# A change to a kernel

A Trainium2 kernel in raw Bass. Each change is traced through the code before it is run; then its result is given, and at the end why.

## The inputs

From the reference program:

~~~python
kernel_name = 'mk_flamingo_gated_d2_seqx_r4_fdd3f1'
~~~

The reference program's inputs, by name, type and shape:

~~~text
x: float32 [32, 128, 256]
ctx_1024: float32 [32, 128, 256]
mask_BxS2_ik0: int32 [32, 128]
g_xattn: float32 [2]
g_ffn: float32 [2]
L0_xattn_Wq: float32 [256, 256]
L0_xattn_bq: float32 [256]
L0_xattn_Wk: float32 [256, 256]
L0_xattn_bk: float32 [256]
L0_xattn_Wv: float32 [256, 256]
L0_xattn_bv: float32 [256]
L0_xattn_Wo: float32 [256, 256]
L0_xattn_bo: float32 [256]
L0_ffn_Wr: float32 [256, 8]
L0_ffn_br: float32 [8]
L0_ffn_W_up: float32 [4, 256, 682]
L0_ffn_b_up: float32 [4, 682]
L0_ffn_W_down: float32 [8, 682, 256]
L0_ffn_b_down: float32 [8, 256]
L1_xattn_w_sim: float32 [768]
L1_xattn_b_sim: float32 [1]
L1_xattn_W_qv: float32 [1024, 256]
L1_xattn_b_qv: float32 [256]
L1_ffn_wg: float32 [256, 8]
L1_ffn_W: float32 [8, 256, 256]
L1_ffn_b: float32 [8, 256]
~~~

## The kernel

This version passes the check below. Parts that the changes do not touch are left out, as marked.

~~~python
import numpy as np
import concourse.bass as bass
from concourse import mybir
from contextlib import ExitStack
F32 = mybir.dt.float32
BF16 = mybir.dt.bfloat16
I32 = mybir.dt.int32
ALU = mybir.AluOpType
ACT = mybir.ActivationFunctionType
AX = mybir.AxisListType
REDUCE_MAX = bass.bass_isa.ReduceOp.max
P = 128
BATCHES, SEQ, D = 32, 128, 256
TOKENS = BATCHES * SEQ
# ... lines 15 to 17 left out
HALVES = D // P
HEADS, HD = 16, 16
EXPERTS = 8
TILES = TOKENS // P
SLOTW = 32
WIDE = D + EXPERTS
CAP = TOKENS // EXPERTS
# ... lines 25 to 28 left out
class Semaphores:
    def __init__(self, nc):
        self.nc, self.made = nc, []
    def __enter__(self):
        return self
    def new(self, name):
        self.made.append(self.nc.alloc_semaphore(name))
        return self.made[-1]
    def __exit__(self, *exc):
        if exc[0] is None:
            self.nc.clear_and_free_semaphores(self.made)
            self.nc.all_engine_barrier()
# ... lines 41 to 60 left out
def steps(engine, emit, tail):
    for k in range(4):
        emit(Step(0, k))
    with engine.Fori(1, TILES // 4 - 1) as base:
        for k in range(4):
            emit(Step(base, k))
    for k in range(4 + tail):
        emit(Step(TILES // 4 - 1, k))
# ... lines 69 to 73 left out
TOK_T = TOKENS // P
def front(nc, S, T):
# ... lines 76 to 78 left out
    with ExitStack() as ctx:
        sb = lambda n, s, d=F32: ctx.enter_context(nc.sbuf_tensor(n, s, d))
        two = lambda n, s, d=F32: [sb(f"{n}{i}", s, d) for i in range(2)]
        sem = ctx.enter_context(Semaphores(nc)).new
        ident, ident_b, x1 = S["ident"], S["ident_b"], S["x1"]
# ... lines 84 to 92 left out
        c_in, xn = two("c_in", [P, QUAD, D]), two("xn", [P, QUAD, D])
# ... lines 94 to 97 left out
        v_all = sb("v_all", [P, TILES, D])
# ... lines 99 to 106 left out
        attn, attnT = sb("attn", [P, D]), sb("attnT", [P, HALVES, P])
        vareps1 = two("b_vareps", [P, QUAD])
        stats1 = two("b_stats", [P, 6])
        ps = [ctx.enter_context(nc.psum_tensor(f"pb{i}", [P, 512], F32)) for i in range(8)]
        ps_s, ps_st, ps_ctx, ps_ctxT = ps[0:2], ps[2:4], ps[4], ps[5]
        ps_aT, ps_nmT = ps[6][:, 0:D], ps[6][0:2 * HEADS, D:D + P // 2].bitcast(BF16)
        ps_o = ps[7][:, 0:WIDE]
        ps_xq, ps_v, ps_ck = ps[2:4], ps[4:6], ps[6:8]
        ps_lgT, ps_lg = ps[0][:, 0:P], ps[1][:, 0:P]
        ps_mid, ps_key, ps_ext = ps[1][:, 0:EXPERTS], ps[1][:, 0:2 * BATCHES], ps[1][:, 0:3 * EXPERTS]
        mask_in, gates_in, made, tanh_s, chain, added_s, mask_out, key_ps, key_s = (sem("pa_" + n) for n in (
            "mask_in", "gates_in", "made", "tanh", "chain", "added", "mask_out", "key_ps", "key"))
        wk_in, wq_in, wv_in, wr_in, wo_in, filled_s = (sem("pa_" + n) for n in ("wk", "wq", "wv", "wr", "wo", "filled"))
        x_in_s, c_in_s = [sem(f"pa_x{i}") for i in range(4)], [sem(f"pa_c{i}") for i in range(2)]
        spread_s, cT_out = sem("pa_spread"), [sem(f"pa_cT_out{i}") for i in range(2)]
        (stats_s, mom0_s, ve_s, rstd_s, std_s, xn_s, ct_ps, xt_ps, ct_s, xt_s, k_ps, q_ps, v_ps, hik_s, hiq_s, lok_s, loq_s, v_s,
         mid_ps, mid_s, lgT_ps, lgT_s, lg_ps, lg_s, many_s, ext_ps, ext_s, thbo_s) = (sem("pa_" + n) for n in (
            "stats", "mom0", "ve", "rstd", "std", "xn", "ct_ps", "xt_ps", "ct", "xt", "k_ps", "q_ps", "v_ps", "hik", "hiq", "lok",
            "loq", "v", "mid_ps", "mid", "lgT_ps", "lgT", "lg_ps", "lg", "many", "ext_ps", "ext", "thbo"))
        k_out, q_out = ([sem(f"pa_{n}_out{i}") for i in range(2)] for n in ("k", "q"))
        ones_in = sem("pb_ones")
        ve1_s, rstd1_s = sem("pb_ve"), sem("pb_rstd")
# ... lines 129 to 137 stand in the diff
        is_tile = lambda t: 0 <= t < TILES
        END = TILES + 3
        of_tile = lambda t: slice(t % QUAD * P, (t % QUAD + 1) * P)
        of_quad = lambda q: slice(q * QUAD, (q + 1) * QUAD)
        dma16 = lambda q: 16 * (q // 2 + 1)
        def rows_of(stack, t, h, n):
            base = h // PAIRS * HALF
            return stack[t // QUAD % 3][base:base + n, h % PAIRS, of_tile(t)]
        @block.sync
        def _(sp):
# ... lines 148 to 155 left out
            def load_x(q):
                sp.dma_start(x1[:, of_quad(q), 0:D], x_t[:, of_quad(q), :]).then_inc(x_in_s[q % 4], 16)
# ... lines 158 to 180 left out
            def load_keys(q, half):
# ... lines 182 to 188 left out
                sp.dma_start(ks[q % 3][at + 3 * HD:at + ROWS, :, :], T["mask_row"][q * QT:(q + 1) * QT].unsqueeze(0).unsqueeze(0).broadcast_to(
# ... lines 190 to 241 left out
            for s in range(0, END):
# ... lines 243 to 250 left out
                        sp.dma_start(qs[2][r:r + 1, :, :], qs[0][r:r + 1, :, :]).then_inc(ones_in, 16)
                        sp.dma_start(ks[2][r + 1:r + 3, :, :], ks[0][r + 1:r + 3, :, :]).then_inc(ones_in, 16)
                q = s // QUAD + 2
                if q < QUADS:
                    if s % QUAD in (0, 2):
                        load_queries(q, s % QUAD // 2)
                    if s % QUAD in (1, 3):
                        load_keys(q, s % QUAD // 2)
                t = s - 2
                if is_tile(t) and t % 2:
# ... lines 261 to 267 stand in the diff
        def _(pool):
            G = nc.gpsimd
            G.memset(ident[:], 0.0).then_inc(made, 1)
            G.memset(ident_b[:], 0.0).then_inc(made, 1)
            G.memset(S["minus_half"][:], -0.5).then_inc(made, 1)
            G.memset(S["eps"][:], LN_EPS).then_inc(made, 1)
            pool.wait_ge(made, 4)
            for m in (ident, ident_b):
                G.affine_select(out=m[:], in_=m[:], compare_op=ALU.not_equal, fill=1.0, base=0,
                                pattern=[[-1, P]], channel_multiplier=1).then_inc(made, 1)
# ... lines 278 to 285 left out
            def deviations(q):
# ... lines 287 to 292 left out
                if q >= 2:
                    pool.wait_ge(xn_s, q - 1)
# ... lines 295 to 299 left out
            def widen(t):
# ... lines 301 to 303 left out
                G.tensor_tensor(v_wide[t % 2][:, :, 0:HD], v_all[:, t, :].rearrange("p (h d) -> p h d", h=HEADS),
                                S["zero"][:, 0:D].rearrange("p (h d) -> p h d", h=HEADS), ALU.add).then_inc(vw_s, 1)
# ... lines 306 to 313 left out
            def add_bias(t):
                pool.wait_ge(lg_s, t // QUAD + 1)
                pool.wait_ge(xn_s, t // QUAD + 1)
                G.tensor_tensor(x1[:, t, :], x1[:, t, :], bo[:], ALU.add).then_inc(xb_s, 1)
            def deviations1(q):
                pool.wait_ge(mom_s, (q + 1) * QUAD)
# ... lines 320 to 347 left out
        def _(dve):
# ... lines 349 to 373 left out
            def statistics(q):
# ... lines 375 to 377 left out
                for t in range(QUAD):
                    V.bn_stats(stats[:, t, :], x1[:, q * QUAD + t, 0:D]).then_inc(stats_s, 1)
                settle(nc, S, dve, stats_s, QUAD * (q + 1))
                if q >= 2:
                    dve.wait_ge(xn_s, q - 1)
# ... lines 383 to 386 left out
            def norm(q):
                dve.wait_ge(rstd_s, q + 1)
                dve.wait_ge(mom0_s, q + 1)
                if q >= 2:
                    dve.wait_ge(xt_ps, q - 1)
                for t in range(QUAD):
                    ins = V.tensor_scalar(xn[q % 2][:, t, :], x1[:, q * QUAD + t, 0:D], moments[q % 2][:, t, 0:1], rstd[q % 2][:, t:t + 1],
                                          ALU.subtract, ALU.mult)
                ins.then_inc(xn_s, 1)
# ... lines 396 to 400 left out
            def x_logits(q):
                dve.wait_ge(lg_ps, q + 1)
                dve.wait_ge(std_s, q + 1)
                V.tensor_tensor(x1[:, of_quad(q), D:WIDE], ps_lg.rearrange("p (t c) -> p t c", c=SLOTW)[:, :, 0:EXPERTS],
                                std[q % 2][:].unsqueeze(2).broadcast_to([P, QUAD, EXPERTS]), ALU.mult).then_inc(lg_s, 1)
            def values(q, j):
                dve.wait_ge(v_ps, 2 * q + j + 1)
                V.tensor_tensor(v_all[:, q * QUAD + 2 * j:q * QUAD + 2 * j + 2, :], ps_v[j][:].rearrange("p (a d) -> p a d", a=2),
                                bias_v[:].unsqueeze(1).broadcast_to([P, 2, D]), ALU.add).then_inc(v_s, 1)
# ... lines 410 to 417 left out
            def normalise(t):
# ... lines 419 to 424 left out
                if t >= 1:
                    dve.wait_ge(aT_ps, t)
                V.tensor_tensor(attn[:].rearrange("p (h d) -> p h d", h=HEADS), heads[:, :, 0:HD],
                                inv_sum[:].unsqueeze(2).broadcast_to([P, HEADS, HD]), ALU.mult).then_inc(attn_s, 1)
            def residual(t):
                dve.wait_ge(o_ps, t + 1)
                dve.wait_ge(xb_s, t + 1)
                V.scalar_tensor_tensor(x1[:, t, :], ps_o, S["tanh_g"][:, 0:1], x1[:, t, :], ALU.mult, ALU.add).then_inc(x1_s, 1)
            def statistics1(t):
                dve.wait_ge(x1_s, t + 1)
                if t >= 2:
                    dve.wait_ge(mom_s, t - 1)
                V.bn_stats(stats1[t % 2][:], x1[:, t, 0:D]).then_inc(st1_s, 1)
            def moments1(t):
                dve.wait_ge(st1_s, t + 1)
                V.bn_aggr(S["moments"][:, t, :], stats1[t % 2][:]).then_inc(mom_s, 1)
# ... lines 441 to 446 left out
            for q in range(QUADS - 1):
# ... lines 448 to 454 left out
                if q == 1:
                    key_columns()
                    dve.wait_ge(wo_in, 80)
                    V.tensor_copy(bo_many[:], bo_col[:].unsqueeze(2).broadcast_to([P, HALVES, P])).then_inc(many_s, 1)
# ... lines 459 to 500 left out
        def _(act):
            A = nc.scalar
            def turned_keys(q):
# ... lines 504 to 507 left out
                for h in range(HALVES):
                    A.activation(cT[q % 2][:, h, :], ps_ck[h][:], ACT.Copy).then_inc(ct_s, 1)
            def turned_queries(q):
# ... lines 511 to 513 left out
                for h in range(HALVES):
                    A.activation(xT[q % 2][:, h, :], ps_xq[h][:], ACT.Copy).then_inc(xt_s, 1)
            def high_parts(q, j, h):
# ... lines 517 to 520 left out
                A.activation(parts[q % 2][:, j, h, 0, :], bank[h][:], ACT.Identity, bias=bias_qk[:, j, h:h + 1]).then_inc(hi_s, 1)
            def logits_turned(q):
# ... lines 523 to 525 left out
                A.activation(lgT[:], ps_lgT, ACT.Copy).then_inc(lgT_s, 1)
            def max_out(t):
# ... lines 528 to 530 left out
                A.activation(nmT[t % 2][:], ps_nmT, ACT.Copy).then_inc(nmT_s, 1)
            def exponentials(t, u):
# ... lines 533 to 535 left out
                for b in range(2):
                    A.activation(probs[2 * u + b][:], ps_st[b][:].rearrange("p (h q) -> p h q", h=4), ACT.Exp,
                                 bias=key_cols[:, 1, t:t + 1], scale=key_cols[:, 0, t:t + 1]).then_inc(exp_s, 1)
# ... lines 539 to 564 left out
            for s in range(0, END):
                t = s - 1
                if is_tile(t):
# ... lines 568 to 570 left out
                    A.activation(ctxT[:], ps_ctx[:], ACT.Copy).then_inc(ctxT_s, 1)
# ... lines 572 to 578 left out
                if is_tile(t):
                    act.wait_ge(aT_ps, t + 1)
                    if t >= 1:
                        act.wait_ge(o_ps, t)
                    A.activation(attnT[:], ps_aT.rearrange("p (h t) -> p h t", h=HALVES), ACT.Copy).then_inc(aT_s, 1)
# ... lines 584 to 799 left out
    def __init__(self, on_sync, on_gpsimd, on_scalar, on_vector, on_tensor, first_weights=None, clear_slots=None, small_loads=None, bulk_loads=None,
                 tables_on_gpsimd=None, tables_on_vector=None, tables_on_tensor=None, idx_s=None, rows_out=None, cleared_s=None, found_a=None,
                 added=None, all_added=None, sent_s=None, stored_s=None):
        self.on_sync, self.on_gpsimd, self.on_scalar, self.on_vector, self.on_tensor = on_sync, on_gpsimd, on_scalar, on_vector, on_tensor
        self.first_weights, self.clear_slots, self.small_loads, self.bulk_loads = first_weights, clear_slots, small_loads, bulk_loads
        self.tables_on_gpsimd, self.tables_on_vector, self.tables_on_tensor = tables_on_gpsimd, tables_on_vector, tables_on_tensor
        self.idx_s, self.rows_out, self.cleared_s, self.found_a = idx_s, rows_out, cleared_s, found_a
        self.added, self.all_added, self.sent_s, self.stored_s = added, all_added, sent_s, stored_s
def route_stage(nc, S, T, sem, sb, ps):
    E, TT, N = EXPERTS, TOK_T, EXPERTS * TOK_T
# ... lines 810 to 836 left out
    place_i, place, place_half = sb("place_i", [P, CAP // P], I32), sb("place", [P, CAP // P]), sb("place_half", [P, CAP // P])
# ... lines 838 to 853 left out
    cleared_s, reach_s, sel_s = sem("pc_cleared"), sem("pc_reach"), sem("pc_sel")
    moves_s, split_s, base_s, cnta_s, end_s, ways_s = (sem("pc_" + n) for n in ("moves", "split", "base", "cnta", "end", "ways"))
    candidates = lambda i: i + 4 if i < HIGH else i + 7
    shift_s, lg_s, idx_s = (sem("pc_" + n) for n in ("shift", "lg", "idx"))
# ... lines 858 to 862 left out
    def clear_slots(sp):
        sp.dma_start(T["slots"].rearrange("(t p) d -> p t d", p=P),
                     S["zero"][:].unsqueeze(1).broadcast_to([P, TOKENS // P, ROW1])).then_inc(cleared_s, 16)
    def on_gpsimd(pool):
# ... lines 867 to 875 left out
        for c in range(3):
            nc.gpsimd.memset(limit[:, c:c + 1], (CAP - 0.5, CAP - 0.5, 2.0 * CAP - TOKENS - 1.0)[c]).then_inc(ways_s, 1)
# ... lines 878 to 889 left out
    def on_scalar(act):
# ... lines 891 to 893 left out
        nc.scalar.activation(keys[:], ps_k[:, 0:2 * P], ACT.Copy).then_inc(key_s, 1)
# ... lines 895 to 905 left out
        nc.scalar.activation(riseT[:], ps_rise[:, 0:2 * P].rearrange("p (g k) -> p g k", g=2), ACT.Copy).then_inc(riseT_s, 1)
# ... lines 907 to 914 left out
    def on_vector(dve):
        V = nc.vector
        V.tensor_tensor(logits[:], S["x1"][:, :, D:WIDE], affine[:, :, 0:1].broadcast_to([P, TT, E]), ALU.mult).then_inc(lg_s, 1)
        dve.wait_ge(lg_s, 1)
        V.tensor_tensor(logits[:], logits[:], S["br"][:].unsqueeze(1).broadcast_to([P, TT, E]), ALU.add).then_inc(lg_s, 1)
# ... lines 920 to 924 left out
        V.tensor_tensor(ex[:], lg, tmax[:].unsqueeze(2).broadcast_to([P, TT, E]), ALU.subtract).then_inc(sub_s, 1)
# ... lines 926 to 930 left out
        V.tensor_tensor(score[:], ex[:], tsum[:].unsqueeze(2).broadcast_to([P, TT, E]), ALU.mult).then_inc(sc_s, 1)
# ... lines 932 to 938 left out
        V.tensor_copy(place[:], place_i[:]).then_inc(bit_s, 1)
        dve.wait_ge(bit_s, 6)
        V.tensor_scalar(place_half[:], place[:], 0.5, None, ALU.add).then_inc(bit_s, 1)
        dve.wait_ge(ways_s, 11)
        V.tensor_tensor(moves[:], bit_f[:].unsqueeze(2).unsqueeze(3).broadcast_to([P, ROUNDS, 2, 4]),
                        ways[:].unsqueeze(1).broadcast_to([P, ROUNDS, 2, 4]), ALU.mult).then_inc(moves_s, 1)
# ... lines 945 to 986 left out
        V.tensor_scalar(part[:], high[:], found[:], float(1 << 2 * LOW), ALU.subtract, ALU.mult).then_inc(split_s, 1)
# ... lines 988 to 1002 left out
        V.tensor_copy(thr_row[:], thr[0:E, :].bitcast(F32).broadcast_to([E, P])).then_inc(row_s, 1)
# ... lines 1004 to 1022 left out
        V.tensor_tensor(rank[:], rank[:], n_above[:].unsqueeze(2).broadcast_to([P, E, TT]), ALU.add).then_inc(rank_s, 1)
# ... lines 1024 to 1044 left out
        V.tensor_tensor(behind[:], scan[:].unsqueeze(2).broadcast_to([P, E, CAP // P, TT]),
                        place[:].unsqueeze(1).unsqueeze(3).broadcast_to([P, E, CAP // P, TT]), ALU.is_le).then_inc(tiles_s, 1)
# ... lines 1047 to 1058 left out
        V.tensor_scalar(tiles[:], tiles[:], float(P), None, ALU.mult).then_inc(tiles_s, 1)
# ... lines 1060 to 1063 left out
        V.tensor_tensor(S["idx"][:], tiles[:], inside[:], ALU.add).then_inc(idx_s, 1)
    def on_tensor(pe):
        pe.wait_ge(sc_s, 1)
        for j in range(2):
            ins = nc.tensor.transpose(ps_k[:, j * P:(j + 1) * P], score[:, j * SEG:(j + 1) * SEG, :].rearrange("p t e -> p (t e)"),
                                      S["ident"][:])
        ins.then_inc(keyT_s, 1)
        pe.wait_ge(bit_s, 6)
        for i in range(ROUNDS):
            pe.wait_ge(cnta_s, i + 1)
            pe.wait_ge(cnt_s, 2 * i + 2)
            if i >= 1:
                pe.wait_ge(reach_s, i)
            nc.tensor.matmul(ps_n[:, 0:3], same[:], count[i % 2][:], start=True, stop=True).then_inc(tot_s, 1)
        pe.wait_ge(row_s, 1)
        nc.tensor.transpose(ps_t[:, 0:E], thr_row[:], S["ident"][0:E, 0:E]).then_inc(thrT_s, 1)
        pe.wait_ge(cmp_s, 2)
        pe.wait_ge(tab_s, 5)
        pe.wait_ge(thrb_s, 1)
        flat = lambda m: m[:].rearrange("p e t -> p (e t)")
        nc.tensor.matmul(ps_t[:, N:2 * N], S["ones_b"][:], flat(above), start=True, stop=True)
        running_count(nc, flat(equal), S["before"], S["ones_b"], ps_c).then_inc(cnt1_s, 1)
        pe.wait_ge(ch_s, 1)
        pe.wait_ge(sel_s, 2)
        running_count(nc, flat(chosen), upto, S["ones_b"], ps_i).then_inc(cnt2_s, 1)
        halves = lambda m, g: m[:, 4 * g:4 * g + 4, :].rearrange("p e t -> p (e t)")
        pe.wait_ge(start_s, 1)
        for g in range(2):
            ins = nc.tensor.transpose(ps_start[:, g * P:(g + 1) * P], halves(start, g), S["ident"][:])
        ins.then_inc(startT_ps, 1)
        pe.wait_ge(rise_s, 2)
        for g in range(2):
            ins = nc.tensor.transpose(ps_rise[:, g * P:(g + 1) * P], halves(rise, g), S["ident"][:])
        ins.then_inc(riseT_ps, 1)
        pe.wait_ge(riseT_s, 1)
        for g in range(2):
            pe.wait_ge(step_s, g + 1)
            for c in range(CAP // P):
                for e in range(4 * g, 4 * g + 4):
                    rows = slice(e % 4 * TT, (e % 4 + 1) * TT)
                    ins = nc.tensor.matmul(ps[e][:, c * P:(c + 1) * P], reach[rows, g, c * P:(c + 1) * P], riseT[rows, g, :],
                                           start=True, stop=True)
            ins.then_inc(look_ps, 4)
    return Stage(on_sync, on_gpsimd, on_scalar, on_vector, on_tensor, clear_slots=clear_slots, idx_s=idx_s, rows_out=out_s, cleared_s=cleared_s, found_a=found_a)
def expert_choice_stage(nc, S, T, sem, sb, ps, route):
    MT = -(-FFN // P)
    LAST = FFN - (MT - 1) * P
    ST = CAP // P
    two = lambda n, s, d=F32: [sb(f"{n}{i}", s, d) for i in range(2)]
    ident = S["ident"]
    rows, gate = two("rows", [P, ST, ROW0]), two("gate", [P, ST])
    xg, gT = two("xg", [P, ST, D]), two("gT", [P, HALVES, CAP])
    w_up, b_up, w_dn = S["w_up"], S["b_up"], S["w_dn"]
    mid = [[sb(f"mid{i}_{m}", [P, CAP if m < MT - 1 else CAP // 2]) for m in range(MT)] for i in range(2)]
    y = two("y", [P, ST, D])
    ps_t, ps_y, ps_u = ps[0:2], ps[2:4], ps[4:8]
    rows_in = [[sem(f"pd_rows{i}_{c}") for c in range(ST)] for i in range(2)]
    up_in, b_in, dn_in = ([sem(f"pd_{n}{i}") for i in range(2)] for n in ("up", "b_in", "dn"))
    xg_s = sem("pd_xg")
    added, one_s, t_ps, gT_s, gate_s, u_ps, mid_s, y_ps, y_s = (sem("pd_" + n) for n in (
        "added", "one", "t_ps", "gT", "gate", "u_ps", "mid", "y_ps", "y"))
# ... lines 1125 to 1141 left out
    def expert(sp, e):
        i = e % 2
        if e >= 2:
            sp.wait_ge(y_ps, (e - 1) * ST)
# ... lines 1146 to 1163 left out
    def on_gpsimd(pool):
        def gather(e):
            if e >= 2:
                pool.wait_ge(xg_s, (e - 1) * ST)
                pool.wait_ge(gate_s, e - 1)
            for c in range(ST):
                pool.indirect_dma_start(
                    out=rows[e % 2][:, c, :], out_offset=None, in_=T["rows0"],
                    in_offset=bass.IndirectOffsetOnAxis(ap=S["idx"][:, e, c:c + 1], axis=0)).then_inc(rows_in[e % 2][c], 16)
        def add(e):
            for j, c in enumerate(ORDER):
                pool.wait_ge(y_s, e * ST + j + 1)
                if e and j == 0:
                    pool.wait_ge(added, e * 16 * ST)
                pool.indirect_dma_start(
                    out=T["resid"], out_offset=bass.IndirectOffsetOnAxis(ap=S["idx"][:, e, c:c + 1], axis=0),
# ... lines 1180 to 1185 stand in the diff
            if e + 2 < EXPERTS:
                gather(e + 2)
            add(e)
    def on_vector(dve):
        for i in range(2):
            nc.vector.memset(mid[i][MT - 1][:], 1.0).then_inc(one_s, 1)
        def normalise(e):
            i = e % 2
            if e >= 2:
                dve.wait_ge(t_ps, e - 1)
            for c in range(ST):
                dve.wait_ge(rows_in[i][c], 16 * (e // 2 + 1))
                nc.vector.tensor_scalar(xg[i][:, c, :], rows[i][:, c, 0:D], rows[i][:, c, WIDE:WIDE + 1], rows[i][:, c, WIDE + 1:WIDE + 2],
                                        ALU.mult, ALU.add).then_inc(xg_s, 1)
        def prepare(e):
            i = e % 2
            dve.wait_ge(t_ps, e + 1)
# ... lines 1203 to 1205 left out
            if e >= 2:
                dve.wait_ge(y_s, (e - 1) * ST)
            nc.vector.tensor_scalar(gate[i][:], rows[i][:, :, D + e], S["tanh_g"][:, 2:3], None, ALU.mult).then_inc(gate_s, 1)
# ... lines 1209 to 1211 left out
        for e in range(EXPERTS):
# ... lines 1213 to 1217 left out
            for j, c in enumerate(ORDER):
                dve.wait_ge(y_ps, e * ST + j + 1)
                if e >= 2 and j == 0:
                    dve.wait_ge(added, (e - 1) * 16 * ST)
                nc.vector.tensor_scalar(y[e % 2][:, c, :], here(c), gate[e % 2][:, c:c + 1], None, ALU.mult).then_inc(y_s, 1)
    def on_scalar(act):
        act.wait_ge(one_s, 2)
        for e in range(EXPERTS):
            i = e % 2
            act.wait_ge(t_ps, e + 1)
            if e >= 2:
                act.wait_ge(u_ps, (e - 1) * MT)
            nc.scalar.activation(gT[i][:, 0, :], ps_t[0][:], ACT.Copy).then_inc(gT_s, 1)
            act.wait_ge(b_in[e // 2 % 2], 48 * (e // 4 + 1))
            for m in range(MT):
                n, k = width(m), e * MT + m
                act.wait_ge(u_ps, k + 1)
                if e >= 2 and m == 0:
                    act.wait_ge(y_ps, (e - 1) * ST)
                if m < MT - 1:
                    nc.scalar.activation(mid[i][m][:], ps_u[k % 4][:], ACT.Silu, bias=b_up[e // 2 % 2][:, m:m + 1]).then_inc(mid_s, 1)
                else:
                    for c in (0, 2):
                        at = half_of(c, n)
                        nc.scalar.activation(mid[i][m][at, :], ps_u[k % 4][at, 0:CAP // 2], ACT.Silu,
                                             bias=b_up[e // 2 % 2][at, m:m + 1]).then_inc(mid_s, 1)
    def on_tensor(pe):
        def turn(e):
            if e >= 1:
                pe.wait_ge(gT_s, e * 2)
            if e >= 2:
                pe.wait_ge(y_s, (e - 1) * ST)
            for c in range(ST):
                pe.wait_ge(xg_s, e * ST + c + 1)
                for h in range(HALVES):
                    ins = nc.tensor.transpose(ps_t[h][:, c * P:(c + 1) * P], xg[e % 2][:, c, h * P:(h + 1) * P], ident[:])
            ins.then_inc(t_ps, 1)
# ... lines 1255 to 1270 left out
        def down(e):
            pe.wait_ge(dn_in[e % 2], 80 * (e // 2 + 1))
            pe.wait_ge(mid_s, mid_at((e + 1) * MT - 1))
            for pair in (0, 1):
                if pair == 0 and e:
                    pe.wait_ge(y_s, (e - 1) * ST + 2)
                if pair == 1:
                    pe.wait_ge(gT_s, min(e + 2, EXPERTS) * 2)
                    if e:
                        pe.wait_ge(y_s, e * ST)
# ... lines 1281 to 1284 left out
                for c in (pair, pair + 2):
# ... lines 1286 to 1288 left out
                    ins.then_inc(y_ps, 1)
# ... lines 1290 to 1295 left out
    return Stage(on_sync, on_gpsimd, on_scalar, on_vector, on_tensor, first_weights=first_weights, added=added, all_added=EXPERTS * 16 * ST)
ROW1 = D + 4
DROPPED = 2 * TOKENS
def bidirectional_stage(nc, S, T, sem, sb, ps, route, ffn):
    E = EXPERTS
    two = lambda n, s, d=F32: [sb(f"{n}{i}", s, d) for i in range(2)]
    ident = S["ident"]
# ... lines 1303 to 1314 left out
    a_w, a_n, aT = two("a_w", [P, QUAD, P]), sb("a_n", [P, QUAD, P]), sb("d_aT", [P, QUAD, P])
# ... lines 1316 to 1320 left out
    xb = two("dxb", [P, QUAD, D])
    x3T = sb("d_x3T", [P, HALVES, QT])
    rows = S["x1"][:, :, 0:ROW1]
    lgT, lgs = sb("r_lgT", [P, P]), sb("r_lgs", [P, QUAD, E])
    prob, first = sb("r_prob", [P, QUAD, E]), sb("r_first", [P, QUAD, E])
# ... lines 1326 to 1328 left out
    rank, kept, place = sb("r_rank", [P, QUAD, E]), sb("r_kept", [P, QUAD, E]), sb("r_place", [P, QUAD, E])
# ... lines 1330 to 1334 left out
    wf_s, w_s, tab_s, mid_ps, mid_s = (sem("pe_" + n) for n in ("wf", "w", "tab", "mid_ps", "mid"))
    x_in_s, c_in_s = [sem(f"pe_xin{i}") for i in range(3)], [sem(f"pe_cin{i}") for i in range(3)]
    (st_s, mom_s, ve_s, rstd_s, shift_s, enc_s, te_ps, encT_s, encW_s, sim_ps, max_s, exp_s, inv_s,
     an_s, at_ps, aT_s, top_s, v_ps, vtop_s, vexp_s, vinv_s, batt_ps, batt_s, hc_ps, hrow_s, hcT_ps, hcol_s, wc_s, hq_ps, hqT_s, ehqT_s,
     xb_s, out_ps, x3_s, st4_s, mom4_s, ve4_s, rstd4_s, x3_ps, x3T_s, lgT_ps, lgT_s, lg_ps, lgs_s, stored_s) = (sem("pe_" + n) for n in (
# ... lines 1340 to 1343 left out
    cT_in = [sem(f"pe_cT{i}") for i in range(2)]
    sub_s, pexp_s, chosen_s, cnt_ps, counted_s, slot_s, dest_s, sent_s, chain, put_chain = (sem("pr_" + n) for n in (
# ... lines 1346 to 1355 left out
    def load_x(sp, q):
        if q >= 3:
            sp.wait_ge(xb_s, q - 2)
# ... lines 1359 to 1380 left out
    def on_sync(sp):
# ... lines 1382 to 1384 left out
        for s in range(QUADS + 1):
# ... lines 1386 to 1390 left out
            if is_quad(u):
                sp.wait_ge(x3_s, 2 * u + 2)
                sp.dma_start(out_t[:, tiles_of(u), :], rows[:, tiles_of(u), 0:D]).then_inc(stored_s, 16)
            if is_quad(s + 3):
                load_c(sp, s + 3)
    def tables_on_gpsimd(pool):
# ... lines 1397 to 1402 left out
        G.iota(tok_i[:], [[-P, TILES]], base=TOKENS, channel_multiplier=-1).then_inc(tab_s, 1)
# ... lines 1404 to 1406 left out
    def on_gpsimd(pool):
        G = nc.gpsimd
        def inverse_deviation(q):
            pool.wait_ge(mom_s, q + 1)
# ... lines 1411 to 1415 left out
        def inverse_deviation4(q):
# ... lines 1417 to 1419 left out
            G.tensor_tensor(rows[:, tiles_of(q), D + 1], vareps4[:], S["minus_half"][:], ALU.pow).then_inc(rstd4_s, 1)
        for s in range(FIRST, LAST):
# ... lines 1422 to 1428 left out
            if is_quad(u):
                pool.wait_ge(dest_s, u + 1)
                pool.wait_ge(route.cleared_s, 16)
                for t in range(u * QUAD, (u + 1) * QUAD):
                    pool.indirect_dma_start(out=T["slots"], out_offset=bass.IndirectOffsetOnAxis(ap=dest[:, t, :], axis=0),
                                            in_=rows[:, t, :], in_offset=None,
                                            bounds_check=TOKENS - 1, oob_is_err=False).then_inc(sent_s, 16)
            if is_quad(s + 2):
                inverse_deviation(s + 2)
            if is_quad(s):
                pool.wait_ge(x_in_s[s % 3], dma16(s))
                if s >= 2:
                    pool.wait_ge(chosen_s, s - 1)
                    pool.wait_ge(x3_s, 2 * (s - 2) + 2)
                G.tensor_tensor(xb[s % 2][:], x_in[s % 3][:], over_d(b_qv[:]), ALU.add).then_inc(xb_s, 1)
    def tables_on_vector(dve):
        V = nc.vector
        dve.wait_ge(tab_s, 7)
# ... lines 1447 to 1452 stand in the diff
        dve.wait_ge(mid_ps, 1)
        for h in range(HALVES):
            V.scalar_tensor_tensor(wg_wide[:, h, 0:E], ps_m[:, 0:E], -1.0 / D, wg[:, h, :], ALU.mult, ALU.add).then_inc(mid_s, 1)
    def on_vector(dve):
        V = nc.vector
        LINKS = 6
        over_e = lambda m: m[:].unsqueeze(2).broadcast_to([P, QUAD, E])
        flat = lambda m: m[:].rearrange("p t e -> p (t e)")
        counts = lambda i: ps_cnt[:, i * QUAD * E:(i + 1) * QUAD * E].rearrange("p (t e) -> p t e", e=E)
# ... lines 1462 to 1464 left out
        def row_max(q):
# ... lines 1466 to 1470 left out
            V.tensor_scalar(top_wide[:], neg_max[q % 2][:].unsqueeze(2).broadcast_to([P, QUAD, SLOTW]), b_sim[:], None,
                            ALU.subtract).then_inc(top_s, 1)
        def scaled_logits(u):
            dve.wait_ge(lg_ps, u + 1)
            dve.wait_ge(rstd4_s, u + 1)
            V.tensor_tensor(lgs[:], ps_lg.rearrange("p (t c) -> p t c", c=SLOTW)[:, :, 0:E],
                            rows[:, tiles_of(u), D + 1].unsqueeze(2).broadcast_to([P, QUAD, E]), ALU.mult).then_inc(lgs_s, 1)
# ... lines 1478 to 1498 left out
        def residual(q, j):
            dve.wait_ge(out_ps, 2 * q + j + 1)
            dve.wait_ge(xb_s, q + 1)
            pair = slice(q * QUAD + 2 * j, q * QUAD + 2 * j + 2)
            V.scalar_tensor_tensor(rows[:, pair, 0:D], ps_o[j][:].rearrange("p (t d) -> p t d", d=D), S["tanh_g"][:, 1:2],
                                   xb[q % 2][:, 2 * j:2 * j + 2, :], ALU.mult, ALU.add).then_inc(x3_s, 1)
            dve.wait_ge(x3_s, 2 * q + j + 1)
            for t in (2 * j, 2 * j + 1):
                V.bn_stats(stats4[:, t, :], rows[:, q * QUAD + t, 0:D]).then_inc(st4_s, 1)
        def moments_of_result(q):
# ... lines 1509 to 1513 left out
            V.tensor_copy(rows[:, tiles_of(q), D], moments4[q % 2][:, :, 0])
        def statistics(q):
# ... lines 1516 to 1521 left out
            ins.then_inc(mom_s, 1)
        def shifts(q):
            dve.wait_ge(rstd_s, q + 1)
            dve.wait_ge(mom_s, q + 1)
# ... lines 1526 to 1546 left out
        def choose(u):
            V.tensor_tensor(first[:], lgs[:], over_e(tmax), ALU.is_equal).then_inc(chain, 1)
# ... lines 1549 to 1551 left out
            V.tensor_tensor(chosen[:], first[:], over_e(best), ALU.is_equal).then_inc(chosen_s, 1)
# ... lines 1553 to 1556 left out
        def put(u):
            dve.wait_ge(cnt_ps, u + 1)
            V.tensor_tensor(rank[:], counts(0), seen[:].unsqueeze(1).broadcast_to([P, QUAD, E]), ALU.add).then_inc(counted_s, 1)
# ... lines 1560 to 1565 left out
            V.tensor_tensor(place[:], place[:], kept[:], ALU.mult).then_inc(put_chain, 1)
            dve.wait_ge(put_chain, 2 * u + 2)
            V.tensor_reduce(slot[:], place[:], AX.X, ALU.add).then_inc(slot_s, 1)
            dve.wait_ge(slot_s, u + 1)
            V.tensor_scalar(dest[:, tiles_of(u), 0], slot[:], float(DROPPED), None, ALU.add).then_inc(dest_s, 1)
# ... lines 1571 to 1608 left out
    def on_scalar(act):
# ... lines 1610 to 1618 left out
        for s in range(FIRST, LAST):
# ... lines 1620 to 1627 left out
            if is_quad(u):
# ... lines 1629 to 1631 left out
                for h in range(HALVES):
                    A.activation(x3T[:, h, :], ps_x3[h][:], ACT.Copy).then_inc(x3T_s, 1)
            if is_quad(s):
# ... lines 1635 to 1637 left out
                for t in range(QUAD):
                    A.activation(a_n[:, t, :], a_w[s % 2][:, t, :], ACT.Copy, scale=inv[:, t:t + 1]).then_inc(an_s, 1)
            if is_quad(s + 1):
                normalise(s + 1)
            if is_quad(s):
# ... lines 1643 to 1645 left out
                A.activation(v_exp[:], ps_v, ACT.Exp, bias=v_top[:], accum_out=v_sum[:]).then_inc(vexp_s, 1)
            if is_quad(u):
# ... lines 1648 to 1650 left out
                A.activation(lgT[:], ps_lgT, ACT.Copy).then_inc(lgT_s, 1)
            if is_quad(s):
# ... lines 1653 to 1655 left out
                A.activation(aT[:], ps_s[:].rearrange("p (t j) -> p t j", t=QUAD), ACT.Copy).then_inc(aT_s, 1)
# ... lines 1657 to 1659 left out
            if is_quad(s + 1):
# ... lines 1661 to 1664 left out
                for h in range(HALVES):
                    A.activation(encW[:, h, :], ps_e[h][:], ACT.Identity, bias=w_sim[:, 1, h:h + 1], scale=w_sim[:, 2, h:h + 1]).then_inc(encW_s, 1)
            if is_quad(s):
# ... lines 1668 to 1670 left out
                for h in range(HALVES):
                    if h == 1:
                        act.wait_ge(ehqT_s, 2 * s + 1)
                    A.activation(hqT[s % 2][:, h, :], ps_hq[h][:], ACT.Copy).then_inc(hqT_s, 1)
            if is_quad(s + 1):
# ... lines 1676 to 1678 left out
                for h in range(HALVES):
                    A.activation(encT[(s + 1) % 2][:, h, :], ps_e[h][:], ACT.Copy).then_inc(encT_s, 1)
# ... lines 1681 to 1689 left out
    def on_tensor(pe):
# ... lines 1691 to 1712 left out
        def logits_back(u):
            pe.wait_ge(lgT_s, u + 1)
            M.transpose(ps_lg, lgT[:], ident[:]).then_inc(lg_ps, 1)
# ... lines 1716 to 1749 left out
        def columns_back(q):
            pe.wait_ge(vexp_s, q + 1)
            M.transpose(ps_batt, v_exp[:], ident[:]).then_inc(batt_ps, 1)
# ... lines 1753 to 1770 left out
        def context_back(q):
            pe.wait_ge(hrow_s, q + 1)
            for h in range(HALVES):
                ins = M.transpose(ps_hcT[:, h * P:(h + 1) * P], hc_row[:, h * P:(h + 1) * P], ident[:])
            ins.then_inc(hcT_ps, 1)
        def turn(q):
            pe.wait_ge(enc_s, QUAD * (q + 1))
            if is_quad(q - 3):
                pe.wait_ge(lgs_s, q - 2)
            for h in range(HALVES):
                for t in range(QUAD):
                    ins = M.transpose(ps_e[h][:, t * P:(t + 1) * P], enc[q % 2][:, t, h * P:(h + 1) * P], ident[:])
            ins.then_inc(te_ps, 1)
        def turn_result(q):
# ... lines 1785 to 1787 left out
            for h in range(HALVES):
                for t in range(QUAD):
                    ins = M.transpose(ps_x3[h][:, t * P:(t + 1) * P], rows[:, q * QUAD + t, h * P:(h + 1) * P], ident[:])
# ... lines 1791 to 1804 left out
        for s in range(FIRST, LAST):
# ... lines 1806 to 1826 left out
            if is_quad(s + 1):
                turn(s + 1)
# ... lines 1829 to 1837 left out
    return Stage(on_sync, on_gpsimd, on_scalar, on_vector, on_tensor, small_loads=small_loads, bulk_loads=bulk_loads,
                 tables_on_gpsimd=tables_on_gpsimd, tables_on_vector=tables_on_vector, tables_on_tensor=tables_on_tensor,
                 sent_s=sent_s, stored_s=stored_s)
def first_choice_stage(nc, S, T, sem, sb, ps, bidir):
    ST = CAP // P
    two = lambda n, s, d=F32: [sb(f"{n}{i}", s, d) for i in range(2)]
    rows, xn = [sb(f"g_rows{i}", [P, ST, ROW1]) for i in range(4)], [sb(f"g_xn{i}", [P, ST, D]) for i in range(3)]
    rT = two("g_rT", [P, HALVES, CAP])
    w, bias = S["w_1"], S["b_1"]
# ... lines 1847 to 1852 stand in the diff
        if e >= 4:
            sp.wait_ge(y_s, (e - 3) * ST)
        sp.dma_start(w[e % 4][:], T["W1"][e].rearrange("(h p) n -> p h n", p=P)).then_inc(w_in[e % 4], 16)
        sp.dma_start(bias[e % 4][:], T["b1"][e].partition_broadcast(P)).then_inc(w_in[e % 4], 16)
    def first_weights(sp):
        for e in range(4):
            weights(sp, e)
    def on_sync(sp):
        sp.wait_ge(bidir.sent_s, 16 * TILES)
# ... lines 1862 to 1868 stand in the diff
            pool.wait_ge(idx_s, e + 1)
            for c in range(ST):
                pool.wait_ge(y_s, e * ST + c + 1)
                pool.indirect_dma_start(out=T["out"], out_offset=bass.IndirectOffsetOnAxis(ap=idx[e % 2][:, c:c + 1], axis=0),
                                        in_=y[e % 2][:, c, :], in_offset=None,
                                        bounds_check=TOKENS - 1, oob_is_err=False).then_inc(sent[e % 2], 16)
# ... lines 1875 to 1945 stand in the diff
            S[name] = ctx.enter_context(nc.sbuf_tensor("k_" + name, shape, dtype))
        keep_one("idx", [P, EXPERTS, CAP // P], I32)
        keep("w_up", 2, [P, HALVES, FFN])
        keep("b_up", 2, [P, MT])
        keep("w_dn", 2, [P, MT, D])
        keep_one("w_f", [P, 4, HALVES, D])
        keep_one("w_sim", [P, 3, HALVES])
        keep_one("w1_wide", [P, HALVES, SLOTW])
        keep_one("b_sim", [P, 1])
# ... lines 1955 to 1964 left out
        keep_one("tok_i", [P, TILES], I32)
# ... lines 1966 to 1968 left out
        ps = [ctx.enter_context(nc.psum_tensor(f"pc{i}", [P, 512], F32)) for i in range(8)]
        with ExitStack() as part:
            sb = lambda n, s, d=F32: part.enter_context(nc.sbuf_tensor(n, s, d))
            route = route_stage(nc, S, T, sem, sb, ps)
            ffn = expert_choice_stage(nc, S, T, sem, sb, ps, route)
        with ExitStack() as part:
            sb = lambda n, s, d=F32: part.enter_context(nc.sbuf_tensor(n, s, d))
            bidir = bidirectional_stage(nc, S, T, sem, sb, ps, route, ffn)
        with ExitStack() as part:
            sb = lambda n, s, d=F32: part.enter_context(nc.sbuf_tensor(n, s, d))
            last = first_choice_stage(nc, S, T, sem, sb, ps, bidir)
        block = ctx.enter_context(nc.Block())
        @block.sync
        def _(sp):
# ... lines 1983 to 1985 left out
            ffn.on_sync(sp, {4: route.clear_slots, 5: bidir.bulk_loads, 6: last.first_weights})
            bidir.on_sync(sp)
            last.on_sync(sp)
        @block.gpsimd
        def _(pool):
# ... lines 1991 to 1994 left out
            last.on_gpsimd(pool)
        @block.scalar
        def _(act):
# ... lines 1998 to 2000 left out
            last.on_scalar(act)
        @block.vector
        def _(dve):
# ... lines 2004 to 2007 left out
            last.on_vector(dve)
        @block.tensor
        def _(pe):
            route.on_tensor(pe)
            bidir.tables_on_tensor(pe)
            ffn.on_tensor(pe)
            bidir.on_tensor(pe)
            last.on_tensor(pe)
def program(nc, T):
    with ExitStack() as ctx:
        def keep(name, shape, dtype=F32):
            return ctx.enter_context(nc.sbuf_tensor("s_" + name, shape, dtype))
        S = {name: keep(name, shape, dtype) for name, shape, dtype in (
            ("ident", [P, P], F32), ("ident_b", [P, P], BF16), ("minus_half", [P, QUAD], F32), ("eps", [P, QUAD], F32), ("spare", [P, 1], F32), ("tanh_g", [P, 4], F32),
            ("zero", [P, ROW1], F32), ("moments", [P, TILES, 2], F32),
# ... lines 2023 to 2028 stand in the diff
    import concourse.bacc as bacc
    from concourse.bass_utils import run_bass_kernel_spmd
    laid = {
        "x": inputs["x"].reshape(TOKENS, D), "ctx": inputs["ctx_1024"].reshape(TOKENS, D), "mask": inputs["mask_BxS2_ik0"],
        "g_xattn": inputs["g_xattn"], "g_ffn": inputs["g_ffn"],
    }
    for name in ("Wq", "bq", "Wk", "bk", "Wv", "bv", "Wo", "bo"):
        laid[name] = inputs["L0_xattn_" + name]
    for name in ("Wr", "br", "W_up", "b_up", "W_down", "b_down"):
# ... lines 2038 to 2046 left out
    for name, a in laid.items():
        a = np.ascontiguousarray(a)
        arrays["in_" + name] = a
        T[name] = nc.dram_tensor("in_" + name, a.shape, mybir.dt.from_np(a.dtype), kind="ExternalInput").ap()
    for name, shape, dtype in (
            ("mask_row", (TOKENS,), BF16), ("ctxT", (D, TOKENS), F32), ("qparts", (2, D, TOKENS), BF16), ("kparts", (2, D, TOKENS), BF16),
            ("resid", (TOKENS, D), F32), ("rows0", (TOKENS, ROW0), F32),
            ("slots", (TOKENS, ROW1), F32)):
        T[name] = nc.dram_tensor("scratch_" + name, shape, dtype, kind="Internal").ap()
    T["out"] = nc.dram_tensor("result", (TOKENS, D), F32, kind="ExternalOutput").ap()
    program(nc, T)
    r = run_bass_kernel_spmd(nc, [arrays], core_ids=[0])
    return r.results[0]["result"].reshape(BATCHES, SEQ, D)
~~~

## The check

Each version is built for the chip and then run in the instruction-level simulator with its race detector on. The run must end, and the outputs must be finite and agree with the reference within bounds. A version can fail by a data race, a semaphore race, a deadlock, NaN or inf, wrong values, a read of memory that it has not written, or a refusal by the build. The simulator fills memory that was never written with NaN and refuses most reads of bytes that still belong to an earlier tile. The race detector takes semaphore waits and drains, with what follows from them, as order. Queue order serves between TensorE's matmuls and transposes, except in the row-tile case below; on another engine it does not order a compute instruction's write after an earlier compute instruction's read, whatever the distance. It also counts as data races, when nothing orders them, two engines on one PSUM bank and 32-partition quadrant, reads included; two matmuls from different row tiles of one tiling mode into one bank and quadrant; and two Pool instructions in which different Q7 cores both read or both write the same 16 partitions, the cores being counted from each operand's start partition. A wait on an engine's compute instruction covers its earlier compute instructions. Most reads of SBUF or PSUM bytes last written under another tensor's name are refused, padding included.

## Change 1, to the kernel above

~~~diff
--- before.py
+++ after.py
@@ -129,9 +129,10 @@
         q_in, k_in = [sem(f"pb_q{i}") for i in range(3)], [sem(f"pb_k{i}") for i in range(3)]
         nm_in = [sem(f"pb_nm{i}") for i in range(2)]
         (s_ps, max_s, nm_hi_s, nm_s, nmT_ps, nmT_s, st_ps, exp_s, av_ps, ctxT_s, ctxT_ps, inv_s, attn_s, aT_ps, aT_s,
-         o_ps, x1_s, st1_s, mom_s, vw_s, xb_s, x1_out) = (sem("pb_" + n) for n in (
+         o_ps, x1_s, st1_s, mom_s, vw_s, xb_s) = (sem("pb_" + n) for n in (
             "s_ps", "max", "nm_hi", "nm", "nmT_ps", "nmT", "st_ps", "exp", "av_ps", "ctxT", "ctxT_ps", "inv",
-            "attn", "aT_ps", "aT", "o_ps", "x1", "st1", "mom", "vw", "xb", "x1out"))
+            "attn", "aT_ps", "aT", "o_ps", "x1", "st1", "mom", "vw", "xb"))
+        x1_out = S["x1_out"]
         block = ctx.enter_context(nc.Block())
         tiled = lambda name: T[name].rearrange("(t p) d -> p t d", p=P)
         x_t, c_t, x1_t, rows_t = tiled("x"), tiled("ctx"), tiled("resid"), tiled("rows0")
@@ -261,7 +262,6 @@
                     sp.wait_ge(x1_s, t + 1)
                     sp.dma_start(x1_t[:, t - 1:t + 1, :], x1[:, t - 1:t + 1, 0:D]).then_inc(x1_out, 16)
                     sp.dma_start(rows_t[:, t - 1:t + 1, 0:D], x1[:, t - 1:t + 1, 0:D]).then_inc(x1_out, 16)
-            sp.wait_ge(x1_out, 16 * TILES)
             for i in range(2):
                 sp.wait_ge(cT_out[i], 16 * QUADS // 2)
         @block.gpsimd
@@ -1180,6 +1180,7 @@
                     in_=y[e % 2][:, c, :], in_offset=None, compute_op=ALU.add).then_inc(added, 16)
         pool.wait_ge(route.idx_s, 1)
         pool.wait_ge(route.rows_out, 32)
+        pool.wait_ge(S["x1_out"], 16 * TILES)
         gather(0)
         gather(1)
         for e in range(EXPERTS):
@@ -1447,6 +1448,7 @@
         V.tensor_copy(rev[:], rev_i[:])
         V.tensor_copy(base[:], base_i[:])
         V.memset(seen[:], 0.0)
+        dve.wait_ge(S["x1_out"], 16 * TILES)
         V.tensor_copy(rows[:, :, D + 3], tok_i[:])
         dve.wait_ge(w_s, 64)
         V.tensor_copy(w1_wide[:], w_sim[:, 0, :].unsqueeze(2).broadcast_to([P, HALVES, SLOTW])).then_inc(mid_s, 1)
@@ -1847,6 +1849,8 @@
     yb, y, idx = two("g_yb", [P, ST, D]), two("g_y", [P, ST, D]), two("g_idx", [P, ST], I32)
     sent = [sem(f"pg_sent{i}") for i in range(2)]
     in_s, w_in = ([sem(f"pg_{n}{i}") for i in range(4)] for n in ("in", "w"))
+    half_s = sem("pg_half")
+    place = lambda e, c: ps[6 if (e, c) == (0, 1) else 4 + e % 2 * 2 + c // 2][:, c % 2 * D:(c % 2 + 1) * D]
     xn_s, t_ps, rT_s, y_ps, yb_s, y_s, idx_s = (sem("pg_" + n) for n in ("xn", "t_ps", "rT", "y_ps", "yb", "y", "idx"))
     slots_t = T["slots"].rearrange("(c p) d -> p c d", p=P)
     def weights(sp, e):
@@ -1862,7 +1866,11 @@
         for e in range(EXPERTS):
             if e >= 4:
                 weights(sp, e)
-            sp.dma_start(rows[e % 4][:], slots_t[:, e * ST:(e + 1) * ST, :]).then_inc(in_s[e % 4], 16)
+            if e == 0:
+                for j in range(2):
+                    sp.dma_start(rows[0][:, 2 * j:2 * j + 2, :], slots_t[:, 2 * j:2 * j + 2, :]).then_inc((in_s[0], half_s)[j], 16)
+            else:
+                sp.dma_start(rows[e % 4][:], slots_t[:, e * ST:(e + 1) * ST, :]).then_inc(in_s[e % 4], 16)
     def on_gpsimd(pool):
         pool.wait_ge(bidir.stored_s, 16 * QUADS)
         for e in range(EXPERTS):
@@ -1875,71 +1883,94 @@
         for par in range(2):
             pool.wait_ge(sent[par], 16 * ST * EXPERTS // 2)
     def on_scalar(act):
-        def emit(e, par, first, last):
-            for h in range(HALVES):
-                act.wait_ge(t_ps, e + 1)
-                if not first:
-                    act.wait_ge(y_ps, (e - 1) * 2)
-                nc.scalar.activation(rT[par][:, h, :], ps[par * 2 + h][:], ACT.Copy).then_inc(rT_s, 1)
         for e in range(EXPERTS):
-            emit(e, e % 2, e < 2, e == EXPERTS - 1)
+            for j in range(2):
+                act.wait_ge(t_ps, 2 * e + j + 1)
+                if e >= 2:
+                    act.wait_ge(y_ps, (e - 2) * ST + 2 * j + 2)
+                nc.scalar.activation(rT[e % 2][:, :, 2 * j * P:2 * (j + 1) * P], ps[e % 2 * 2 + j][:].rearrange("p (h t) -> p h t", h=HALVES),
+                                     ACT.Copy).then_inc(rT_s, 1)
     def on_vector(dve):
         def norm(e):
-            dve.wait_ge(in_s[e % 4], 16 * (e // 4 + 1))
             if e >= 3:
-                dve.wait_ge(t_ps, e - 2)
+                dve.wait_ge(t_ps, 2 * (e - 2))
             for c in range(ST):
+                if c % 2 == 0:
+                    dve.wait_ge(half_s if e == 0 and c else in_s[e % 4], 16 * (e // 4 + 1) if e else 16)
                 nc.vector.tensor_scalar(xn[e % 3][:, c, :], rows[e % 4][:, c, 0:D], rows[e % 4][:, c, D:D + 1], rows[e % 4][:, c, D + 1:D + 2],
                                         ALU.subtract, ALU.mult).then_inc(xn_s, 1)
-        def emit(e, par, first, last):
+        def index(e):
+            if e >= 2:
+                dve.wait_ge(sent[e % 2], 16 * (e // 2) * ST)
+            nc.vector.tensor_scalar(idx[e % 2][:], rows[e % 4][:, :, D + 3], -1.0, float(TOKENS), ALU.mult, ALU.add).then_inc(idx_s, 1)
+        def result(e, c):
+            nc.vector.scalar_tensor_tensor(y[e % 2][:, c, :], yb[e % 2][:, c, :], rows[e % 4][:, c, D + 2:D + 3],
+                                           rows[e % 4][:, c, 0:D], ALU.mult, ALU.add).then_inc(y_s, 1)
+        def chunk(e, c):
+            dve.wait_ge(w_in[e % 4], 32 * (e // 4 + 1))
+            dve.wait_ge(y_ps, e * ST + c + 1)
+            nc.vector.tensor_tensor(yb[e % 2][:, c, :], place(e, c), bias[e % 4][:], ALU.add).then_inc(yb_s, 1)
+            dve.wait_ge(yb_s, e * ST + c + 1)
+            result(e, c)
+        def pair(e, j):
+            dve.wait_ge(w_in[e % 4], 32 * (e // 4 + 1))
+            dve.wait_ge(y_ps, e * ST + 2 * j + 2)
+            nc.vector.tensor_tensor(yb[e % 2][:, 2 * j:2 * j + 2, :], ps[4 + e % 2 * 2 + j][:].rearrange("p (c d) -> p c d", c=2),
+                                    bias[e % 4][:].unsqueeze(1).broadcast_to([P, 2, D]), ALU.add).then_inc(yb_s, 2)
+            dve.wait_ge(yb_s, e * ST + 2 * j + 2)
+            for c in (2 * j, 2 * j + 1):
+                result(e, c)
+        norm(0)
+        index(0)
+        norm(1)
+        for e in range(EXPERTS):
+            if e == 0:
+                chunk(0, 0)
+                chunk(0, 1)
+            else:
+                pair(e, 0)
             if e + 2 < EXPERTS:
                 norm(e + 2)
-            if not first:
-                dve.wait_ge(sent[par], 16 * (e // 2) * ST)
-            nc.vector.tensor_scalar(idx[par][:], rows[e % 4][:, :, D + 3], -1.0, float(TOKENS), ALU.mult, ALU.add).then_inc(idx_s, 1)
-            dve.wait_ge(w_in[e % 4], 32 * (e // 4 + 1))
-            for j in range(2):
-                dve.wait_ge(y_ps, e * 2 + (j + 1))
-                nc.vector.tensor_tensor(yb[par][:, 2 * j:2 * j + 2, :], ps[4 + par * 2 + j][:].rearrange("p (c d) -> p c d", c=2),
-                                        bias[e % 4][:].unsqueeze(1).broadcast_to([P, 2, D]), ALU.add).then_inc(yb_s, 1)
-                dve.wait_ge(yb_s, e * 2 + (j + 1))
+            pair(e, 1)
+            if e + 1 < EXPERTS:
+                index(e + 1)
+    def on_tensor(pe):
+        def turn(e, j):
+            pe.wait_ge(xn_s, e * ST + 2 * j + 2)
+            if e >= 2:
+                pe.wait_ge(rT_s, 2 * (e - 2) + j + 1)
+            for h in range(HALVES):
                 for c in (2 * j, 2 * j + 1):
-                    nc.vector.scalar_tensor_tensor(y[par][:, c, :], yb[par][:, c, :], rows[e % 4][:, c, D + 2:D + 3],
-                                                   rows[e % 4][:, c, 0:D], ALU.mult, ALU.add).then_inc(y_s, 1)
-        norm(0)
-        norm(1)
+                    ins = nc.tensor.transpose(ps[e % 2 * 2 + j][:, (2 * h + c % 2) * P:(2 * h + c % 2 + 1) * P], xn[e % 3][:, c, h * P:(h + 1) * P],
+                                              S["ident"][:])
+            ins.then_inc(t_ps, 1)
+        def pair(e, j):
+            pe.wait_ge(rT_s, 2 * e + j + 1)
+            if j == 0:
+                pe.wait_ge(w_in[e % 4], 32 * (e // 4 + 1))
+            if e >= 2:
+                pe.wait_ge(yb_s, (e - 2) * ST + 2 * j + 2)
+            if (e, j) == (1, 0):
+                pe.wait_ge(yb_s, 2)
+            for c in (2 * j, 2 * j + 1):
+                for h in range(HALVES):
+                    ins = nc.tensor.matmul(place(e, c), rT[e % 2][:, h, c * P:(c + 1) * P],
+                                           w[e % 4][:, h, :], start=(h == 0), stop=(h == HALVES - 1))
+                ins.then_inc(y_ps, 1)
+        turn(0, 0)
+        turn(0, 1)
         for e in range(EXPERTS):
-            emit(e, e % 2, e < 2, e == EXPERTS - 1)
-    def on_tensor(pe):
-        def turn(e, par, first):
-            pe.wait_ge(xn_s, (e + 1) * ST)
-            if not first:
-                pe.wait_ge(rT_s, (e - 1) * 2)
-            for h in range(HALVES):
-                for c in range(ST):
-                    ins = nc.tensor.transpose(ps[par * 2 + h][:, c * P:(c + 1) * P], xn[e % 3][:, c, h * P:(h + 1) * P], S["ident"][:])
-            ins.then_inc(t_ps, 1)
-        def emit(e, par, first, last):
-            if not last:
-                turn(e + 1, 1 - par, first and par == 0)
-            pe.wait_ge(rT_s, (e + 1) * 2)
-            pe.wait_ge(w_in[e % 4], 32 * (e // 4 + 1))
-            if not first:
-                pe.wait_ge(yb_s, (e - 1) * 2)
-            for c in range(ST):
-                for h in range(HALVES):
-                    ins = nc.tensor.matmul(ps[4 + par * 2 + c // 2][:, c % 2 * D:(c % 2 + 1) * D], rT[par][:, h, c * P:(c + 1) * P],
-                                           w[e % 4][:, h, :], start=(h == 0), stop=(h == HALVES - 1))
-                if c % 2:
-                    ins.then_inc(y_ps, 1)
-        turn(0, 0, True)
-        for e in range(EXPERTS):
-            emit(e, e % 2, e < 2, e == EXPERTS - 1)
+            pair(e, 0)
+            if e + 1 < EXPERTS:
+                turn(e + 1, 0)
+            pair(e, 1)
+            if e + 1 < EXPERTS:
+                turn(e + 1, 1)
     return Stage(on_sync, on_gpsimd, on_scalar, on_vector, on_tensor, first_weights=first_weights)
 def behind_attention(nc, S, T):
     MT = -(-FFN // P)
     with ExitStack() as ctx:
-        sem = ctx.enter_context(Semaphores(nc)).new
+        sem = S["sem"]
         def keep(name, count, shape, dtype=F32):
             S[name] = [ctx.enter_context(nc.sbuf_tensor(f"k_{name}{i}", shape, dtype)) for i in range(count)]
         def keep_one(name, shape, dtype=F32):
@@ -2023,6 +2054,8 @@
             ("br", [P, EXPERTS], F32), ("affine", [P, TILES, 2], F32), ("ones_b", [P, P], BF16), ("before", [P, P], BF16),
             ("keep", [P, EXPERTS, TILES], F32))}
         S["x1"] = keep("x1", [P, TILES, WIDE])
+        S["sem"] = ctx.enter_context(Semaphores(nc)).new
+        S["x1_out"] = S["sem"]("x1_out")
         front(nc, S, T)
         behind_attention(nc, S, T)
 def kernel(**inputs):
~~~

### Trace

Step 1, the hunks in order.
- Front's semaphore tuple loses `x1_out`; the name is bound to `S["x1_out"]`, created in `program`.
- Front's sync queue loses `sp.wait_ge(x1_out, 16 * TILES)`.
- The expert stage's Pool queue gains that wait before `gather(0)`.
- `tables_on_vector` gains it before the write of `rows[:, :, D + 3]`.
- The last stage gains `half_s` and `place`, which puts chunk (0,1) in bank 6.
- The load of `rows[0]` for e=0 is split in two.
- ACT, DVE and PE of the last stage are rewritten. Transposes are grouped by chunk pair in `ps[e%2*2+j]`, `t_ps` counts 2 per expert, `y_ps` 4, `yb_s` 4 and `rT_s` 2.
- `behind_attention` takes `S["sem"]`, and `program` makes the shared `Semaphores`.

Step 2, the count of `x1_out`. TILES is 32. Stores are issued for odd t, so 16 times, two DMAs of 16 each: 16·2·16 = 512 = 16·32. Both new waits ask for 512, the full total, so no partial count is read. The Trainium skill's DMA page warns that intermediate values prove nothing when DMAs share a semaphore; only the total is used here.

Step 3, does front's exit clear the semaphore under DMAs in flight? Front's `__exit__` clears `self.made` of front's own object. `x1_out` is made by the object entered in `program`, whose exit comes after `behind_attention`. It is allocated before front's semaphores, so no number is shared. That closes it.

Step 4, what may now meet the stores still in flight? They read `x1[..., 0:D]`, which lives in `S`, and write `resid` and `rows0[..., 0:D]`.
- Readers of `rows0`: the gathers on Pool, after its wait for 512.
- Writers of `resid`: the accumulating DMAs on Pool, after the same wait.
- Writers of `x1[..., 0:D]`: bidir's `residual` on DVE, `rows[:, pair, 0:D]`. DVE has passed `dve.wait_ge(S["x1_out"], 16 * TILES)` if `tables_on_vector` runs earlier on that queue; those calls are left out, though `on_vector` needs the tables.
- Route's DVE only reads x1. Pool writes column D+1, outside 0:D.
- `load_x`'s waits before reading `resid` are partly left out, but it needs the finished adds, each of which follows Pool's wait.

No unordered access appears in the printed lines. Both waits are on DMAs issued before front ended, so neither can block for ever.

Step 5, the split load. For e=0, j=0 raises `in_s[0]` to 16 and j=1 raises `half_s` to 16. `norm(0)` waits `in_s[0]` ≥ 16 at c=0 and `half_s` ≥ 16 at c=2. `index(0)` reads column D+3 of all four chunks, but follows `norm(0)`, so both halves have landed. For e=4 one DMA brings `in_s[0]` to 32, and `norm(4)` waits 16·2 = 32. The e=4 write of `rows[0]` follows `sp.wait_ge(y_s, 4)`, which covers every DVE read of expert 0. For e=5 the wait is 8: `index(1)` stands before `pair(1,0)` on DVE, so 8 covers that too.

Step 6, transposes and `rT`. `turn(e, j)` puts chunk c, half h, at column (2h + c%2)·128 of bank e%2·2+j: 0, 128, 256, 384. ACT reads the bank as [P, 2, 256], h major, into `rT[:, :, 2jP:2(j+1)P]`, so chunk c is at c·128 for each h, where `pair` reads it.
- Bank reuse: `turn(2,0)` waits `rT_s` ≥ 1, ACT's read of bank 0 for expert 0. `turn(2,1)` waits 2. `turn(7,1)` waits 12, the read for (5,1).
- `rT` reuse: ACT at (2,0) waits `y_ps` ≥ 2, so chunks 0 and 1 of expert 0 are multiplied; (7,1) waits 5·4+4 = 24.
- `xn` reuse: `norm(3)` waits `t_ps` ≥ 2, both turns of expert 0; `norm(7)` waits 10, both turns of expert 4.

ACT reads bank 0 while PE fills bank 1, so there is no collision.

Step 7, the matmul banks. Could a DVE read meet a PE write in one bank? (0,0) is bank 4 columns 0:256 and (0,1) is bank 6 columns 256:512. `chunk(0,0)` reads bank 4 after `y_ps` ≥ 1 while PE writes bank 6. `chunk(0,1)` reads bank 6 after 2. `pair(1,0)` on PE writes bank 6 and waits `yb_s` ≥ 2, exactly the second chunk's read. `pair(0,1)` uses bank 5 and `pair(1,1)` bank 7. `pair(2,0)` writes bank 4 after `yb_s` ≥ 2; `pair(3,0)` writes bank 6 after 6; `pair(7,1)` writes bank 7 after 24. DVE's joint read always waits for both chunks, `e*ST + 2*j + 2`.

Within a bank, the second chunk's `start` clears bits of the first, but the first group has already stopped and its data stays, as the Trainium skill's PSUM page states.

Step 8, same-engine hazards on DVE, where queue order does not protect a write after a read. `yb[0]` is written at e=2 after `result(0, c)` read it. `index(2)` stands before `pair(2,0)` and waits `sent[0]` ≥ 64. Those four scatters follow `y_s` ≥ 1..4 on Pool, so the reads have finished. The same wait frees `y[0]` and `idx[0]`. For e=7, `index(7)` waits `sent[1]` ≥ 16·3·4 = 192, the scatters of 1, 3 and 5. Each `result` waits for its `yb_s`: 1, 2, then 4, 6, ... 32.

Step 9, deadlock.
- DVE: norm0, index0, norm1, chunk00, chunk01, norm2, pair(0,1), index1, pair(1,0), norm3, pair(1,1), index2.
- PE: turn00, turn01, pair(0,0), turn(1,0), pair(0,1), turn(1,1), pair(1,0), turn(2,0).

`turn(1,0)` needs `xn_s` 6, given by norm1 before DVE blocks. `turn(2,0)` needs 10, given by norm2, which needs only chunk01. `turn(3,0)` needs 14 from norm3, after DVE's pair(1,0), whose matmuls PE has already issued. `norm(4)` needs the e=4 load, released by `y_s` 4. At the end, pair(7,0) and pair(7,1) follow turn(7,1) with norm7 done at e=5. No cycle.

Step 10, stage boundary and legality. The last stage's `rows`, `xn`, `rT`, `yb`, `y` and `idx` and its banks reuse earlier ones, but its first access to these follows `sent_s`, which follows the last `dest_s` and so the final bidir chain through ACT and PE. `then_inc(yb_s, 2)` has a parallel in `then_inc(look_ps, 4)`. Operands keep engine, dtype and memory kinds; SBUF does not grow, and two more semaphores are live in the back part. The total is not printed.

Step 11, weighing. Nothing certain or possible was found to fail. The riskiest new access is chunk (0,1) in bank 6 before expert 1 uses that bank, closed by `if (e, j) == (1, 0): pe.wait_ge(yb_s, 2)`. Next come the stores left in flight past front, closed by the two waits for 512. The forecast is a pass, with residual doubt in the omitted lines around `resid`.

Verdict before the run: it passes the check (chance of passing: 87 in 100).

### Result

The version passed the check. It also gave the right result on a Trainium2 chip.

## Why change 1 passed

A near version failed with a semaphore race:

~~~text
SemaphoreRace: DVE (I-8333) waits for semaphore $239 pg_in0 >= 16, which can be met by SP (I-5693) (incremented it to 16) and also by SP (I-5694) (incremented it to 32): on hardware the wait may pass after either.
~~~

From that version to this one:

~~~diff
--- before.py
+++ after.py
@@ -1850,6 +1850,7 @@
     sent = [sem(f"pg_sent{i}") for i in range(2)]
     in_s, w_in = ([sem(f"pg_{n}{i}") for i in range(4)] for n in ("in", "w"))
+    half_s = sem("pg_half")
+    place = lambda e, c: ps[6 if (e, c) == (0, 1) else 4 + e % 2 * 2 + c // 2][:, c % 2 * D:(c % 2 + 1) * D]
     xn_s, t_ps, rT_s, y_ps, yb_s, y_s, idx_s = (sem("pg_" + n) for n in ("xn", "t_ps", "rT", "y_ps", "yb", "y", "idx"))
-    in_at = lambda e, j: 16 * (e // 4 + 1) + (16 * j if e == 0 else 16 if e % 4 == 0 else 0)
     slots_t = T["slots"].rearrange("(c p) d -> p c d", p=P)
     def weights(sp, e):
@@ -1868,5 +1869,5 @@
             if e == 0:
                 for j in range(2):
-                    sp.dma_start(rows[0][:, 2 * j:2 * j + 2, :], slots_t[:, 2 * j:2 * j + 2, :]).then_inc(in_s[0], 16)
+                    sp.dma_start(rows[0][:, 2 * j:2 * j + 2, :], slots_t[:, 2 * j:2 * j + 2, :]).then_inc((in_s[0], half_s)[j], 16)
             else:
                 sp.dma_start(rows[e % 4][:], slots_t[:, e * ST:(e + 1) * ST, :]).then_inc(in_s[e % 4], 16)
@@ -1896,5 +1897,5 @@
             for c in range(ST):
                 if c % 2 == 0:
-                    dve.wait_ge(in_s[e % 4], in_at(e, c // 2))
+                    dve.wait_ge(half_s if e == 0 and c else in_s[e % 4], 16 * (e // 4 + 1) if e else 16)
                 nc.vector.tensor_scalar(xn[e % 3][:, c, :], rows[e % 4][:, c, 0:D], rows[e % 4][:, c, D:D + 1], rows[e % 4][:, c, D + 1:D + 2],
                                         ALU.subtract, ALU.mult).then_inc(xn_s, 1)
@@ -1909,5 +1910,5 @@
             dve.wait_ge(w_in[e % 4], 32 * (e // 4 + 1))
             dve.wait_ge(y_ps, e * ST + c + 1)
-            nc.vector.tensor_tensor(yb[e % 2][:, c, :], ps[4 + e % 2 * 2 + c // 2][:, c % 2 * D:(c % 2 + 1) * D], bias[e % 4][:], ALU.add).then_inc(yb_s, 1)
+            nc.vector.tensor_tensor(yb[e % 2][:, c, :], place(e, c), bias[e % 4][:], ALU.add).then_inc(yb_s, 1)
             dve.wait_ge(yb_s, e * ST + c + 1)
             result(e, c)
@@ -1950,7 +1951,9 @@
             if e >= 2:
                 pe.wait_ge(yb_s, (e - 2) * ST + 2 * j + 2)
+            if (e, j) == (1, 0):
+                pe.wait_ge(yb_s, 2)
             for c in (2 * j, 2 * j + 1):
                 for h in range(HALVES):
-                    ins = nc.tensor.matmul(ps[4 + e % 2 * 2 + j][:, c % 2 * D:(c % 2 + 1) * D], rT[e % 2][:, h, c * P:(c + 1) * P],
+                    ins = nc.tensor.matmul(place(e, c), rT[e % 2][:, h, c * P:(c + 1) * P],
                                            w[e % 4][:, h, :], start=(h == 0), stop=(h == HALVES - 1))
                 ins.then_inc(y_ps, 1)
~~~

The easiest place to break was the load of `rows[0]`, now two DMAs that the sync queue issues with no wait between them. In the near version both raised `in_s[0]`, and `in_at(0, 0)` asked for 16. The message names that case: DVE I-8333 waits for `pg_in0` >= 16, which SP I-5693 or I-5694 can meet. By the Trainium skill's DMA page, 16 on a semaphore shared by two DMAs in flight does not show which bytes have landed, so `norm(0)` could read chunks 0 and 1 stale.

Now `(in_s[0], half_s)[j]` gives each half its own semaphore. DVE waits 16 on `in_s[0]` at c=0 and 16 on `half_s` at c=2. Expert 4's load, which takes `in_s[0]` to 32, is issued only after `sp.wait_ge(y_s, 4)`, by which time DVE has passed the first wait.

The near diff also moved chunk (0,1) from bank 4 to bank 6. Without that, `chunk(0,0)` could read bank 4 while PE wrote (0,1) into it, which the PSUM page calls a collision. That is likely a second fault of the near version; its message does not show it, and it was not run alone. `pe.wait_ge(yb_s, 2)` at (1,0) then keeps expert 1 out of bank 6 until DVE has read it.

The trace in hindsight. Step 5 decided the case: one DMA per semaphore, 16 on `in_s[0]` and 16 on `half_s`, with expert 4 held behind `y_s` >= 4. It does not say outright that a shared semaphore would fail, though step 2 states that rule. Step 7 closed the other risk with the right banks, 4 and 6, and `yb_s` >= 2. Recounted and right: 512 for `x1_out`, 10 for `norm(7)`, 192 for `index(7)`, 24 for `pair(7,1)`.

Step 4 rested on left-out calls and on unseen waits around `resid`; step 10 on the unprinted bidir chain and space total. The pass settles those doubts for the simulator, and the chip run gave the right result.

To carry over. When one load is split into several DMAs so that a consumer can start on the first part, check that each part waited for separately has its own semaphore, or that the later part's increment is ordered after the wait for the earlier part or after the increments which that wait counts. When a PSUM bank's reader is likewise released part by part, check that the next part's writer is in another bank or quadrant, or waits for that reader.
